# A change to a kernel

A Trainium2 kernel in raw Bass. Each change is traced through the code before it is run; then its result is given, and at the end why.

## The inputs

From the reference program:

~~~python
kernel_name = 'mk_seq_preln_d1_jaxref_r4_89ed1e'
_drawn_inputs = setup_inputs
def setup_inputs(seed: int=0):
    np.random.seed(seed)
    _w = jnp.asarray
    def _L0_attn_setup():
        import jax, jax.numpy as jnp
        import numpy as np
        ALPHA = 1.2
        A = 1.0
        BANDWIDTH = 1.0
        D_INTRINSIC = 2
        SPHERE_RADIUS = 1.0
        NUM_HEADS = 16
        HIDDEN = 256
        HEAD_DIM = HIDDEN // NUM_HEADS
        EPS = 1e-07
        def _l2norm(t):
            n = jnp.sqrt(jnp.sum(t * t, axis=-1, keepdims=True))
            return t / jnp.maximum(n, 1e-12)
        key = jax.random.key(seed)
        k1, k2, k3, k4, k5 = jax.random.split(key, 5)
        B, S = (2, 512)
        scale = 0.02
        return {'x': jax.random.normal(k1, (B, S, HIDDEN), dtype=jnp.float32), 'w_qkv': jax.random.normal(k2, (3 * HIDDEN, HIDDEN), dtype=jnp.float32) * scale, 'b_qkv': jnp.zeros((3 * HIDDEN,), dtype=jnp.float32), 'w_out': jax.random.normal(k3, (HIDDEN, HIDDEN), dtype=jnp.float32) * scale, 'b_out': jnp.zeros((HIDDEN,), dtype=jnp.float32)}
    _L0_attn_in = _L0_attn_setup()
    def _L0_ffn_setup():
        import jax, jax.numpy as jnp
        import numpy as np
        TOP_K = 2
        key = jax.random.key(seed)
        ks = jax.random.split(key, 8)
        B, S, D = (2, 512, 256)
        N_r, N_s = (16, 2)
        u = jax.random.normal(ks[0], (B, S, D), dtype=jnp.float32)
        centroids = jax.random.normal(ks[1], (N_r, D), dtype=jnp.float32)
        expert_biases = jnp.zeros((N_r,), dtype=jnp.float32)
        Wr = jax.random.normal(ks[2], (N_r, D, D), dtype=jnp.float32) * (1.0 / np.sqrt(D))
        br = jax.random.normal(ks[3], (N_r, D), dtype=jnp.float32) * 0.01
        Ws = jax.random.normal(ks[4], (N_s, D, D), dtype=jnp.float32) * (1.0 / np.sqrt(D))
        bs = jax.random.normal(ks[5], (N_s, D), dtype=jnp.float32) * 0.01
        return {'u': u, 'centroids': centroids, 'expert_biases': expert_biases, 'Wr': Wr, 'br': br, 'Ws': Ws, 'bs': bs}
    _L0_ffn_in = _L0_ffn_setup()
    _d = {'L0_attn_x': _L0_attn_in['x'], 'L0_attn_w_qkv': _L0_attn_in['w_qkv'], 'L0_attn_b_qkv': _L0_attn_in['b_qkv'], 'L0_attn_w_out': _L0_attn_in['w_out'], 'L0_attn_b_out': _L0_attn_in['b_out'], 'L0_ffn_centroids': _L0_ffn_in['centroids'], 'L0_ffn_expert_biases': _L0_ffn_in['expert_biases'], 'L0_ffn_Wr': _L0_ffn_in['Wr'], 'L0_ffn_br': _L0_ffn_in['br'], 'L0_ffn_Ws': _L0_ffn_in['Ws'], 'L0_ffn_bs': _L0_ffn_in['bs']}
    _x0 = _d['L0_attn_x']
    _d['L0_attn_x'] = jax.random.normal(jax.random.fold_in(jax.random.key(seed), 1), (2, 2048, 256), dtype=_x0.dtype)
    del _x0
    return _d
def setup_inputs(seed=0):
    import zlib
    import numpy as np
    out = dict(_drawn_inputs(seed))
    spreads = {'L0_attn_b_qkv': (0.0, 0.1),
     'L0_attn_b_out': (0.0, 0.1),
     'L0_ffn_expert_biases': (0.0, 0.8)}
    factors = {'L0_attn_w_qkv': 8.0, 'L0_ffn_br': 8.0, 'L0_ffn_bs': 8.0}
    for name, (base, spread) in spreads.items():
        noise = np.random.default_rng([zlib.crc32(name.encode()), seed]).standard_normal(out[name].shape)
        drawn = base * np.exp(spread * noise) if base else spread * noise
        out[name] = jnp.asarray(drawn.astype(out[name].dtype))
    for name, factor in factors.items():
        out[name] = (out[name] * factor).astype(out[name].dtype)
    return out
~~~

## The kernel

This version passes the check below. Parts that the changes do not touch are left out, as marked.

~~~python
import concourse.bass as bass
from concourse import mybir
from contextlib import ExitStack
def pre_ln_arccos_attention_moe_kernel(nc, x, w_qkv, b_qkv, w_out, b_out, centroids, expert_biases,
                                       Wr, br, Ws, bs, out):
    fp32 = mybir.dt.float32
    bf16 = mybir.dt.bfloat16
    ALU = mybir.AluOpType
    ACT = mybir.ActivationFunctionType
    AX = mybir.AxisListType
    B, S, D = x.shape
    P = 128
    HD = 16
    H = D // HD
    NH = B * H
    KT = S // P
    BT = KT // 2
    NB = 2 * NH
    KC = D // P
    NR = Wr.shape[0]
    NS = Ws.shape[0]
    G = 4
    NG = B * S // (G * P)
    GPB = NG // B
# ... lines 25 to 32 left out
    qk_parts = nc.dram_tensor("qk_parts", (2, 3, NH, HD, S), bf16, kind="Internal").ap()
    head_out = nc.dram_tensor("head_out", (NH, 4, 32, 512), fp32, kind="Internal").ap()
    row_scale = nc.dram_tensor("row_scale", (NH, 4, 512), fp32, kind="Internal").ap()
    NE = NR + 1
    NC = (NE + 1) // 2
    NX = NR + NS
    expert_w = nc.dram_tensor("expert_w", (NC, P, KC, 2 * D), fp32, kind="Internal").ap()
    ctx = ExitStack()
    with ctx:
        def sb(name, shape, dt):
            return ctx.enter_context(nc.sbuf_tensor(name, shape, dt))
        def pb(name, shape, dt):
            return ctx.enter_context(nc.psum_tensor(name, shape, dt))
        def sem(name):
            return ctx.enter_context(nc.semaphore(name))
        X = sb("X", [P, 2, BT, S], fp32)
        V = sb("V", [P, NH, KT, HD], fp32)
        cosc = sb("cosc", [P, 2, S], fp32)
        stacks = sb("stacks", [P, 2, 2, S], bf16)
        vp = sb("vp", [P, 4, 32], fp32)
        ncol = sb("ncol", [P, BT], fp32)
# ... lines 54 to 61 stand in the diff
        u2_t = sb("u2_t", [P, 2, KC, P], fp32)
        gate2 = sb("gate2", [P, 2, NX], fp32)
        gate2_t = sb("gate2_t", [NX, 2, P], fp32)
# ... lines 65 to 71 stand in the diff
        at = [0]
        def carve(dims, dt=fp32, parts=P):
            n = 1
            for d in dims:
                n *= d
            words = n if dt == fp32 else n // 2
            v = flat[0:parts, at[0]:at[0] + words]
            at[0] += words
            assert at[0] <= 2 * BT * S
            if dt != fp32:
                v = v.bitcast(dt)
            if len(dims) == 1:
                return v
            names = "abcd"[:len(dims)]
            return v.rearrange("p (" + " ".join(names) + ") -> p " + " ".join(names),
                               **{m: d for m, d in zip(names, dims)})
        psum = pb("psum", [P, 8, 512], fp32)
# ... lines 89 to 95 stand in the diff
        sq = [carve([2 * D]) for _ in range(2)]
        qn = [carve([2 * D]) for _ in range(2)]
        rest = [carve([2 * D]) for _ in range(2)]
        parts = [carve([3, 2 * D], bf16) for _ in range(4)]
        parts_t = [carve([12, GT], bf16) for _ in range(2)]
# ... lines 101 to 111 stand in the diff
        ssum = [carve([2 * H]) for _ in range(2)]
        norm = [carve([2 * H]) for _ in range(2)]
        rnorm = [carve([2 * H]) for _ in range(2)]
# ... lines 115 to 118 left out
        made = sem("made")
        w_in = sem("w_in")
        w_ps = sem("w_ps")
# ... lines 122 to 127 stand in the diff
        var_ok = sem("var_ok")
        sd_ok = sem("sd_ok")
# ... lines 130 to 142 left out
        pt0_ps = sem("pt0_ps")
        pt1_ps = sem("pt1_ps")
# ... lines 145 to 150 stand in the diff
            if not isinstance(value, int) or value > 0:
                engine.wait_ge(semaphore, value)
        held = sem("held")
        def hold(engine, semaphore, value):
            engine.wait_ge(semaphore, value)
            engine.sem_inc(held, 1)
        TURNS = NG // 2
        NT = NG * G
        def real(k, j):
            return not isinstance(k, int) or 0 <= 2 * G * k + j < NT
        def weight_piece(i):
# ... lines 162 to 170 left out
            return cen_t[:, :, :], bank[:, 0:KC * NR].rearrange("p (k n) -> p k n", k=KC)
        def on(stage, k, j):
            if real(k, j):
                stage(k, j)
        def slots(engine, slot):
            for j in range(2 * G):
                slot(0, j)
# ... lines 178 to 185 stand in the diff
                def load(g, m):
                    pool.dma_start(xin[m], x_rows[bass.ds(g * GT, GT), :].rearrange("(j p) d -> p j d", p=P)
                                   ).then_inc(x_in[m], 16)
                load(0, 0)
# ... lines 190 to 196 stand in the diff
                nc.gpsimd.memset(vp[:, :, :], 0.0).then_inc(made, 1)
                pool.wait_ge(made, 7)
                for m in (ident, identb):
                    nc.gpsimd.affine_select(out=m[:, :], in_=m[:, :], compare_op=ALU.not_equal, fill=1.0,
                                            base=0, pattern=[[-1, P]], channel_multiplier=1).then_inc(made, 1)
                nc.gpsimd.memset(vp[:, :, 17:18], 1.0).then_inc(made, 1)
                for e in range(NR):
                    nc.gpsimd.memset(order[:, e:e + 1], float(NR - e)).then_inc(made, 1)
                nc.gpsimd.memset(gate2[:, :, NR:NX], 1.0 / NS).then_inc(made, 1)
                with pool.Fori(1, TURNS) as k:
                    for m in range(2):
                        hold(pool, x_used, (2 * k + m - 1) * G)
                        load(2 * k + m, m)
# ... lines 210 to 223 stand in the diff
                    if wide == 2 * D:
                        sp.wait_ge(w_sb[1], 4 + c)
                    sp.dma_start(expert_w[c, :, :, 0:wide], stage[c % 2][:, :, 0:wide]).then_inc(we_out[c % 2], 16)
                def step(k, m):
                    hold(sp, pt0_ok, (2 * k + m) * G + G)
                    hold(sp, pt1_ok, (2 * k + m) * G + G)
                    for c in range(4):
                        for p in range(3):
                            dst = qk_parts[c // 2, p, bass.ds((k // (GPB // 2)) * H + c % 2 * 8, 8), :,
                                           bass.ds((k % (GPB // 2)) * 2 * GT + m * GT, GT)]
# ... lines 234 to 242 stand in the diff
            @block.scalar
            def _(act):
                for i in range(0, 8 + NE, 2):
# ... lines 246 to 248 left out
                    dst, src = weight_piece(i)
                    nc.scalar.activation(dst, src, ACT.Copy,
                                         scale=1.0 / NS if i == 5 + NE else 1.0).then_inc(w_sb[0], 1)
# ... lines 252 to 261 left out
                def squares(k, j):
# ... lines 263 to 265 left out
                    nc.scalar.activation(sq[j % 2], ps_qk[j % 2], ACT.Square).then_inc(sq_ok, 1)
# ... lines 267 to 270 left out
                def norms(k, j):
                    act.wait_ge(ss_ok, 2 * G * k + j + 1)
                    nc.scalar.activation(norm[j % 2], ssum[j % 2], ACT.Sqrt).then_inc(norm_ok, 1)
                def high(k, j):
# ... lines 275 to 277 left out
                    nc.scalar.activation(parts[j % 4][:, 0, :], qn[j % 2], ACT.Copy).then_inc(hi_ok, 1)
                def middle(k, j):
                    act.wait_ge(rest_ok, 2 * G * k + j + 1)
                    nc.scalar.activation(parts[j % 4][:, 1, :], rest[j % 2], ACT.Copy).then_inc(mid_ok, 1)
                def evacuate(k, j):
# ... lines 283 to 286 left out
                    q = j % G * P
                    nc.scalar.activation(parts_t[j // G % 2][:, 0:8, q:q + P],
# ... lines 289 to 300 stand in the diff
                copies(0, 0)
                slots(act, slot)
            @block.vector
            def _(dve):
                def statistics(k, m):
# ... lines 306 to 309 left out
                    hold(dve, dve_step, g * (G + 1) + G)
                    for j in range(G):
                        nc.vector.bn_aggr(mv[:, j, :], stats[:, j, :]).then_inc(var_ok, 1)
                def centre(k, m):
# ... lines 314 to 318 left out
                    for j in range(G):
                        nc.vector.tensor_scalar(xn[m % 2][:, j, :], xin[m % 2][:, j, :], mv[:, j, 0:1],
                                                rstd[:, j:j + 1], ALU.subtract, ALU.mult).then_inc(x_used, 1)
                def sums(k, j):
# ... lines 323 to 325 left out
                    nc.vector.reduce_sum(ssum[j % 2], sq[j % 2].rearrange("p (h d) -> p h d", d=HD),
                                         AX.X).then_inc(ss_ok, 1)
                def unit(k, j):
# ... lines 329 to 335 left out
                    nc.vector.tensor_tensor(qn[j % 2].rearrange("p (h d) -> p h d", d=HD),
                                            ps_qk[j % 2].rearrange("p (h d) -> p h d", d=HD),
                                            rnorm[j % 2].unsqueeze(2).broadcast_to([P, 2 * H, HD]),
                                            ALU.mult).then_inc(qn_ok, 1)
                def remainder(k, j):
# ... lines 341 to 343 left out
                    nc.vector.tensor_tensor(rest[j % 2], qn[j % 2], parts[j % 4][:, 0, :],
                                            ALU.subtract).then_inc(rest_ok, 1)
                def low(k, j):
                    dve.wait_ge(mid_ok, 2 * G * k + j + 1)
                    nc.vector.tensor_tensor(parts[j % 4][:, 2, :], rest[j % 2], parts[j % 4][:, 1, :],
                                            ALU.subtract).then_inc(low_ok, 1)
                def evacuate(k, j):
# ... lines 351 to 354 left out
                    nc.vector.tensor_copy(parts_t[j // G % 2][:, 8:12, q:q + P],
                                          ps_pt[1][:, 0:4 * P].rearrange("p (c n) -> p c n", c=4)
# ... lines 357 to 371 stand in the diff
                    if i >= 10 and i < 6 + NE:
                        dve.wait_ge(we_out[(i - 6) // 2 % 2], (i - 6) // 4 * 16)
                    dst, src = weight_piece(i)
                    nc.vector.tensor_copy(dst, src).then_inc(w_sb[1], 1)
                statistics(0, 0)
                centre(0, 0)
                slots(dve, slot)
# ... lines 379 to 390 stand in the diff
                            last = nc.tensor.transpose(banks[i % 2][:, kc * P:(kc + 1) * P],
                                                       w_nat[:, i, kc * P:(kc + 1) * P], ident[:, :])
                        elif i < 7 + NE:
                            nat = wr_nat[:, i - 6, :, :] if i < 6 + NR else ws_sum if i == 6 + NR else wo_nat
                            for oc in range(KC):
                                last = nc.tensor.transpose(banks[i % 2][:, (kc * KC + oc) * P:(kc * KC + oc + 1) * P],
                                                           nat[:, oc, kc * P:(kc + 1) * P], ident[:, :])
                        else:
# ... lines 399 to 404 stand in the diff
                    g = 2 * k + m
                    pe.wait_ge(x_used, g * G + G)
# ... lines 407 to 412 left out
                def project(k, j):
# ... lines 414 to 418 left out
                    q = j % G * P
                    for dst, a, b in ((ps_qk[j % 2], 0, 2 * D), (ps_v[j % 2], 2 * D, 3 * D)):
# ... lines 421 to 427 stand in the diff
                    pe.wait_ge(low_ok, t + 1)
                    for half, (ok, ps) in enumerate(((pt0_ok, pt0_ps), (pt1_ok, pt1_ps))):
                        wait(pe, ok, t)
                        for b in range(8 * half, 8 + 4 * half):
                            mm = nc.tensor.transpose(ps_pt[half][:, (b - 8 * half) * P:(b - 8 * half + 1) * P],
                                                     parts[j % 4][:, b // 4, b % 4 * P:(b % 4 + 1) * P],
                                                     identb[:, :])
                        mm.then_inc(ps, 1)
                def slot(k, j):
# ... lines 437 to 453 stand in the diff
        mult_ok = sem("mult_ok")
        atan_ok = sem("atan_ok")
# ... lines 456 to 459 left out
        sum_ps = sem("sum_ps")
# ... lines 461 to 463 left out
        LAST = NB // 4 - 1
# ... lines 465 to 470 stand in the diff
        side_scale = room[:, 3584:4096].rearrange("p (c n) -> p c n", c=KC)
# ... lines 472 to 485 left out
        s_exp, s_eq, s_first, s_left = small(NR), small(NR), small(NR), small(NR)
# ... lines 487 to 506 left out
        side_e_ps = sem("side_e_ps")
# ... lines 508 to 513 stand in the diff
            for m in range(4):
                emit(0, m)
            with engine.Fori(1, SIDE) as k:
# ... lines 517 to 520 left out
            with engine.Fori(SIDE + 1, LAST) as k:
# ... lines 522 to 525 left out
        def has(k, m):
            return not (isinstance(k, int) and 4 * k + m >= NB)
# ... lines 528 to 546 stand in the diff
                    wide = D if c == NC - 1 else 2 * D
                    sp.dma_start(w_ring[c % 3][:, :, 0:wide], expert_w[c, :, :, 0:wide]).then_inc(side_w[c % 3], 16)
                def side_rows(k):
                    t2 = k - SIDE
                    if not isinstance(k, int) or k > SIDE:
                        hold(sp, side_u_ps, t2)
                        hold(sp, side_out, t2 * 16)
                    q = bass.ds((t2 % 2) * 2 * P, 2 * P)
                    for c in range(KC):
                        sp.dma_start(side_raw[:, c, :], head_out[c * 8:(c + 1) * 8, bass.ds(t2 // 2, 1), 0:HD, q].rearrange(
                            "h o r s -> (h o) r s")).then_inc(side_in, 16)
                        sp.dma_start(side_scale[:, c, :],
                                     row_scale[c * 8:(c + 1) * 8, bass.ds(t2 // 2, 1), q].broadcast_to(
                                         [8, HD, 2 * P])).then_inc(side_in, 16)
                    sp.dma_start(rows2[:, :, :], x_rows[bass.ds(t2 * 2 * P, 2 * P), :].rearrange(
                        "(j p) d -> p j d", p=P)).then_inc(side_in, 16)
                def side_before(k, m):
                    if m == 0 and isinstance(k, int) and k == SIDE:
                        sp.wait_ge(head_stored, H * 16)
                        for dst, r in ((side_den, HD), (side_nrow, HD + 1)):
# ... lines 567 to 576 left out
                def side_after(k, m):
# ... lines 578 to 580 left out
                    if m == 3:
                        for c in range(CH2 + 3, NC):
                            side_chunk(k, c)
                        if not (isinstance(k, int) and k == LAST):
                            for c in range(3):
                                side_chunk(k + 1, c)
                        hold(sp, side_e_ok, (k - SIDE + 1) * 2 * NE)
                        sp.dma_start(out_rows[bass.ds((k - SIDE) * 2 * P, 2 * P), :].rearrange(
                            "(j p) d -> p j d", p=P), rows2[:, :, :]).then_inc(side_out, 16)
                def emit(k, m, side=False):
# ... lines 591 to 600 stand in the diff
                        sp.dma_start(head_out[bass.ds(head, 1)].rearrange("o j r s -> (o j r) s"),
# ... lines 602 to 609 stand in the diff
            @block.tensor
            def _(pe):
                def cosines(dst, m, i, q0, n):
                    buf = m // 2 % 2
                    keys = (m % 2 * BT + i) * P
                    return nc.tensor.matmul(dst, stacks[:, 1, buf, keys:keys + P],
                                            stacks[:, 0, buf, q0:q0 + n], start=True, stop=True)
                def clip(k, m, i):
                    for j in range(4):
                        wait(pe, clip_ok, ((4 * k + m) * BT + i) * 4 + j - 1)
                        cosines(ps_clip[j % 2], m, i, j * 512, 512).then_inc(clip_ps, 1)
                def mult(k, m, i):
                    for j in range(4):
                        wait(pe, mult_ok, ((4 * k + m) * BT + i) * 4 + j - 1)
                        cosines(ps_mult[j % 2], m, i, j * 512, 512).then_inc(mult_ps, 1)
                def add(k, m, i):
                    t = (4 * k + m) * BT + i
# ... lines 627 to 629 left out
                    for j in range(4):
                        mm = nc.tensor.matmul(ps_sum[32 * j:32 * j + 32, :], vp[:, i % 4, :],
# ... lines 632 to 634 left out
                    mm.then_inc(sum_ps, 1)
                def side_chunks(k, a, b):
                    for c in range(a, b):
                        pe.wait_ge(side_w[c % 3], ((k - SIDE) * 3 + c // 3 + 1) * 16)
                        wide = D if c == NC - 1 else 2 * D
                        for h in range(2):
                            wait(pe, side_e_ok, (k - SIDE) * 2 * NE + (4 * c + 2 * h - 2 if c else h - 1))
                            dst = ps_side[h][:, 0:wide]
                            for kc in range(KC):
                                mm = nc.tensor.matmul(dst, u2_t[:, h, kc, :], w_ring[c % 3][:, kc, 0:wide],
                                                      start=(kc == 0), stop=(kc == KC - 1 and wide == 2 * D))
                            if wide == D:
                                mm = nc.tensor.matmul(dst, gate2_t[:, h, :], be_rows[:, :], start=False, stop=True)
                            mm.then_inc(side_e_ps, 1)
                def side_work(k, m):
                    t2 = k - SIDE
                    if m == 0:
                        pe.wait_ge(side_attn, t2 + 1)
                        for h in range(2):
                            dst = ps_misc[:, h * D:(h + 1) * D]
# ... lines 655 to 661 stand in the diff
                        for h in range(2):
                            for c in range(KC):
                                mm = nc.tensor.transpose(ps_misc[:, (h * KC + c) * P:(h * KC + c + 1) * P],
                                                         side_u[:, h, c * P:(c + 1) * P], ident[:, :])
                        mm.then_inc(side_u_ps, 1)
                        pe.wait_ge(side_ut, t2 + 1)
                        for h in range(2):
# ... lines 669 to 675 stand in the diff
                        for h in range(2):
                            mm = nc.tensor.transpose(ps_misc[0:NX, h * P:(h + 1) * P], gate2[:, h, :], ident[:, :])
                        mm.then_inc(side_g_ps, 1)
                        side_chunks(k, 0, CH2)
                    if m == 3:
                        pe.wait_ge(side_gt, t2 + 1)
                        side_chunks(k, CH2, NC)
                def emit(k, m, side=False):
                    if m % 2 == 0 and has(k, m + 2):
                        pe.wait_ge(stack_in, (2 * k + m // 2 + 2) * LOADS)
                    for i in range(BT // 2):
# ... lines 687 to 693 left out
                    if has(k, m + 1):
                        for i in range(BT):
# ... lines 696 to 701 left out
                pe.wait_ge(stack_in, 2 * LOADS)
# ... lines 703 to 709 left out
            def _(dve):
                def clip(k, m, i):
                    t = (4 * k + m) * BT + i
                    wait(dve, square_ok, t - 1)
                    for j in range(4):
                        dve.wait_ge(clip_ps, t * 4 + j + 1)
                        nc.vector.tensor_scalar(cosc[:, i % 2, j * 512:(j + 1) * 512], ps_clip[j % 2],
                                                -CLIP, CLIP, ALU.max, ALU.min).then_inc(clip_ok, 1)
                def mult(k, m, i):
# ... lines 719 to 721 left out
                    for j in range(4):
                        dve.wait_ge(mult_ps, t * 4 + j + 1)
                        part = X[:, m % 2, i, j * 512:(j + 1) * 512]
                        nc.vector.tensor_tensor(part, ps_mult[j % 2], part, ALU.mult).then_inc(mult_ok, 1)
                def values(k, m, i):
                    t = (4 * k + m) * BT + i
                    dve.wait_ge(score_ok, t + 1)
                    wait(dve, sum_ps, t - 3)
                    nc.vector.reciprocal(vp[:, i % 4, HD:HD + 1], ncol[:, i:i + 1]).then_inc(nc_ok, 1)
                    dve.wait_ge(nc_ok, t + 1)
                    nc.vector.tensor_scalar(vp[:, i % 4, 0:HD],
                                            V[:, bass.ds(2 * k + m // 2, 1), m % 2 * BT + i, :].rearrange(
                                                "p o d -> p (o d)"),
                                            vp[:, i % 4, HD:HD + 1], None, ALU.mult).then_inc(vp_ok, 1)
# ... lines 736 to 761 left out
                def side_normal(k):
# ... lines 763 to 768 left out
                    for h in range(2):
                        nc.vector.tensor_scalar(side_u[:, h, :], rows2[:, h, :], s_mean[:, h, 0:1],
                                                s_inv[:, h:h + 1], ALU.subtract, ALU.mult).then_inc(side_u_ok, 1)
# ... lines 772 to 779 left out
                    nc.vector.tensor_tensor(s_exp, logits, spread(s_top), ALU.subtract).then_inc(side_l_ok, 1)
                def spread(v):
                    return v.unsqueeze(2).broadcast_to([P, 2, NR])
                def side_choose(k):
# ... lines 784 to 798 left out
                    nc.vector.tensor_tensor(gate2[:, :, 0:NR], s_exp, s_first, ALU.mult).then_inc(side_gate, 1)
# ... lines 800 to 802 left out
                def side_gather(k, a, b):
                    t2 = k - SIDE
                    for c in range(a, b):
                        for h in range(2):
                            dve.wait_ge(side_e_ps, t2 * 2 * NC + 2 * c + h + 1)
# ... lines 808 to 826 left out
                def emit(k, m, side=False):
# ... lines 828 to 844 left out
                    if m % 2 == 1:
                        head = 2 * k + m // 2
                        dve.wait_ge(sum_ps, (head + 1) * KT)
                        wait(dve, head_stored, head * 16)
                        nc.vector.tensor_copy(evac[:, :], ps_sum).then_inc(sum_ok, 1)
                    if side:
# ... lines 851 to 853 left out
                        if m == 3 and isinstance(k, int) and k == SIDE:
                            assert steps[0] == SCALE_STEPS + PAIR_STEPS
                for i in range(BT):
                    clip(0, 0, i)
                for i in range(BT):
# ... lines 859 to 862 left out
            def _(pool):
                def square(k, m, i):
                    t = (4 * k + m) * BT + i
                    pool.wait_ge(clip_ok, t * 4 + 4)
                    wait(pool, sum_ps, t - 2 * BT + 1)
                    nc.gpsimd.tensor_tensor(X[:, m % 2, i, :], cosc[:, i % 2, :], cosc[:, i % 2, :],
                                            ALU.mult).then_inc(square_ok, 1)
                def emit(k, m, side=False):
                    if has(k, m + 2):
                        for i in range(BT):
# ... lines 873 to 879 stand in the diff
                def tiles(m, a, b):
                    return X[:, m % 2, a:b, :]
                def sines(k, m):
                    n = 4 * k + m
                    for i in range(2):
                        act.wait_ge(square_ok, n * BT + (i + 1) * 4)
                        own = tiles(m, 4 * i, 4 * i + 4)
                        nc.scalar.activation(own, own, ACT.Ln, bias=one_c, scale=-1.0).then_inc(log_ok, 1)
                    for a, b in zip(RECIP_STARTS, RECIP_STARTS[1:] + (BT,)):
# ... lines 889 to 891 left out
                    for i in range(4):
                        act.wait_ge(mult_ok, (n * BT + 2 * i + 2) * 4)
                        own = tiles(m, 2 * i, 2 * i + 2)
                        nc.scalar.activation(own, own, ACT.Arctan).then_inc(atan_ok, 1)
                def scores(k, m):
# ... lines 897 to 902 left out
                    for i in range(BT):
                        act.wait_ge(log2_ok, n * 2 + i // 4 + 1)
                        nc.scalar.activation(X[:, m % 2, i, :], X[:, m % 2, i, :], ACT.Exp, scale=POWER,
                                             accum_out=ncol[:, i:i + 1]).then_inc(score_ok, 1)
                def emit(k, m, side=False):
# ... lines 908 to 913 left out
                    if side and m == 2:
                        act.wait_ge(side_l_ok, k - SIDE + 1)
# ... lines 916 to 925 stand in the diff
        raw = carve([KC, GT])
        scale_b = carve([KC, GT])
# ... lines 928 to 931 left out
        acc = [carve([D]) for _ in range(2)]
        u_t = [carve([KC, P]) for _ in range(2)]
        gate = [carve([NX]) for _ in range(2)]
        gate_t = [carve([P], parts=NX) for _ in range(2)]
# ... lines 936 to 941 left out
        expd = carve([NR])
        esum = carve([1])
        resum = carve([1])
        prob = carve([NR])
        m1 = carve([1])
        t1 = carve([NR])
        w1 = carve([1])
        f1 = carve([NR])
        p2 = carve([NR])
        m2 = carve([1])
        t2 = carve([NR])
        w2 = carve([1])
        f2 = carve([NR])
# ... lines 955 to 961 stand in the diff
        scale_out = sem("scale_out")
# ... lines 963 to 973 left out
        l_ps = sem("l_ps")
# ... lines 975 to 983 left out
        def blocks(engine, emit):
            emit(0)
            with engine.Fori(1, GPB - 1) as k:
                emit(k)
            emit(GPB - 1)
        def final(k, j):
            return isinstance(k, int) and k == GPB - 1 and j == G - 1
        with nc.Block() as block:
            @block.gpsimd
            def _(pool):
                for g in gate:
                    nc.gpsimd.memset(g[:, NR:NX], 1.0 / NS).then_inc(t_made, 1)
            @block.sync
# ... lines 997 to 1004 stand in the diff
                def load_raw(k):
                    for c in range(KC):
                        heads = slice(H + c * 8, H + c * 8 + 8)
                        sp.dma_start(raw[:, c, :], head_out[heads, bass.ds(k, 1), 0:HD, :].rearrange(
                            "h o r s -> (h o) r s")).then_inc(raw_in, 16)
                        sp.dma_start(scale_b[:, c, :], row_scale[heads, bass.ds(k, 1), :].broadcast_to(
                            [8, HD, 512])).then_inc(raw_in, 16)
                def load_x(k):
                    sp.dma_start(xres, x_rows[bass.ds((k + GPB) * GT, GT), :].rearrange("(j p) d -> p j d", p=P)
                                 ).then_inc(xres_in, 16)
                def store(k, j):
                    hold(sp, e_ok, (k * G + j + 1) * NE)
                    sp.dma_start(out_rows[bass.ds(((k + GPB) * G + j) * P, P), :], acc[j % 2]).then_inc(rows_out, 16)
                    hold(sp, rows_out, (k * G + j + 1) * 16)
                def emit(k):
                    last = isinstance(k, int) and k == GPB - 1
                    if not last:
                        hold(sp, attn_ok, k * KC + KC)
                        load_raw(k + 1)
                    for j in range(G):
                        store(k, j)
                        if j == G - 2 and not last:
                            hold(sp, x1_ok, (k + 1) * G)
# ... lines 1028 to 1032 left out
            def _(pe):
                pe.wait_ge(t_in, NC * 16)
                pe.wait_ge(t_made, 2)
                def y(k, j):
                    t = k * G + j
                    if j == 0:
                        pe.wait_ge(attn_ok, k * KC + KC)
                    wait(pe, x1_ok, t)
# ... lines 1041 to 1047 stand in the diff
                    pe.wait_ge(u_ok, t + 1)
                    wait(pe, ut_ok, t)
                    for c in range(KC):
                        mm = nc.tensor.transpose(ps_u[:, c * P:(c + 1) * P], u[:, c * P:(c + 1) * P], ident[:, :])
                    mm.then_inc(u_ps, 1)
                def logits(k, j):
                    t = k * G + j
                    pe.wait_ge(ut_ok, t + 1)
# ... lines 1056 to 1062 stand in the diff
                    wait(pe, gt_ok, t)
                    nc.tensor.transpose(ps_g[0:NX, 0:P], gate[j % 2], ident[:, :]).then_inc(g_ps, 1)
                def experts(k, j, c):
                    wait(pe, e_ok, (k * G + j) * NE + (-3, -1, 0, 2, 4, 6, 8, 10, 12)[c])
                    wide = 2 * D if c < NR // 2 else D
                    dst = ps_e[c % 3][:, 0:wide]
                    for kc in range(KC):
                        mm = nc.tensor.matmul(dst, u_t[j % 2][:, kc, :], we_t[c][:, kc, :],
                                              start=(kc == 0), stop=(kc == KC - 1 and wide == 2 * D))
                    if wide == D:
                        pe.wait_ge(gt_ok, k * G + j + 1)
                        mm = nc.tensor.matmul(dst, gate_t[j % 2], be_rows[:, :], start=False, stop=True)
                    mm.then_inc(e_ps, 1)
# ... lines 1076 to 1099 left out
            def _(act):
# ... lines 1101 to 1109 left out
                def exps(k, j):
                    act.wait_ge(top_ok, k * G + j + 1)
                    nc.scalar.activation(expd, ps_l, ACT.Exp, bias=neg_top, accum_out=esum).then_inc(exp_ok, 1)
# ... lines 1113 to 1127 left out
            def _(dve):
# ... lines 1129 to 1145 left out
                def residual(k, j):
# ... lines 1147 to 1150 left out
                    nc.vector.tensor_tensor(x1, ps_y[:, 0:D], xres[:, j, :], ALU.add).then_inc(x1_ok, 1)
                    dve.wait_ge(x1_ok, t + 1)
                    link(nc.vector.bn_stats(stat, x1))
                    dve.sem_inc(held, 1)
                    nc.vector.bn_aggr(mean, stat).then_inc(var2_ok, 1)
                def centred(k, j):
# ... lines 1157 to 1160 left out
                    nc.vector.tensor_scalar(u, x1, mean[:, 0:1], rdev, ALU.subtract, ALU.mult).then_inc(u_ok, 1)
# ... lines 1162 to 1164 left out
                def highest(k, j):
                    dve.wait_ge(l_ps, k * G + j + 1)
                    link(nc.vector.reduce_max(top, ps_l, AX.X))
                    nc.vector.tensor_scalar(neg_top, top, -1.0, None, ALU.mult).then_inc(top_ok, 1)
                def choose(k, j):
# ... lines 1170 to 1183 left out
                    nc.vector.tensor_tensor(gate[j % 2][:, 0:NR], prob, f2, ALU.mult).then_inc(gate_ok, 1)
# ... lines 1185 to 1253 left out
~~~

## The check

Each version is built for the chip and then run in the instruction-level simulator with its race detector on. The run must end, and the outputs must be finite and agree with the reference within bounds. A version can fail by a data race, a semaphore race, a deadlock, NaN or inf, wrong values, a read of memory that it has not written, or a refusal by the build. The simulator fills memory that was never written with NaN and refuses most reads of bytes that still belong to an earlier tile.

## Change 1, to the kernel above

~~~diff
--- before.py
+++ after.py
@@ -54,8 +54,9 @@
         evac = sb("evac", [P, 512], fp32)
         wo_t = sb("wo_t", [P, KC, D], fp32)
         cen_t = sb("cen_t", [P, KC, NR], fp32)
-        bo_row = sb("bo_row", [1, D], fp32)
-        eb_row = sb("eb_row", [1, NR], fp32)
+        NBIAS = 4 * D + NR
+        bias3 = sb("bias3", [3, NBIAS], bf16)
+        ones3 = sb("ones3", [3, P], bf16)
         be_rows = sb("be_rows", [NX, D], fp32)
         order = sb("order", [P, NR], fp32)
         rows2 = sb("rows2", [P, 2, D], fp32)
@@ -65,7 +66,6 @@
         small2 = sb("small2", [P, 256], fp32)
         ident = sb("ident", [P, P], fp32)
         identb = sb("identb", [P, P], bf16)
-        ones = sb("ones", [1, P], fp32)
         consts = sb("consts", [P, 4], fp32)
         one_c, theta_c, eps_c = consts[:, 0:1], consts[:, 1:2], consts[:, 2:3]
         flat = X[:, :, :, :].rearrange("p a b c -> p (a b c)")
@@ -89,7 +89,8 @@
         banks = [psum[:, i, :] for i in range(8)]
         w_nat = carve([6, D])
         w_t = carve([KC, 3 * D])
-        bq_row = carve([3 * D], parts=1)
+        bias_row = carve([NBIAS], parts=1)
+        bias_part = [carve([NBIAS], bf16, parts=1) for _ in range(3)]
         xin = [carve([G, D]) for _ in range(2)]
         xn = [carve([G, D]) for _ in range(2)]
         xn_t = [carve([KC, GT]) for _ in range(2)]
@@ -101,11 +102,11 @@
         stats = carve([G, 6])
         mv = carve([G, 2])
         wr_nat = carve([NR, KC, D])
-        wo_nat = carve([KC, D])
-        cen_nat = carve([D], parts=NR)
+        cen_nat = evac[0:NR, 0:D]
         spare = cosc[:, :, :].rearrange("p a b -> p (a b)")
         ws_nat = spare[:, 0:NS * KC * D].rearrange("p (e c d) -> p e c d", e=NS, c=KC)
         ws_sum = spare[:, NS * KC * D:(NS + 1) * KC * D].rearrange("p (c d) -> p c d", c=KC)
+        wo_nat = spare[:, (NS + 1) * KC * D:(NS + 2) * KC * D].rearrange("p (c d) -> p c d", c=KC)
         stage = [spare[:, 2048 + 1024 * i:3072 + 1024 * i].rearrange("p (k n) -> p k n", k=KC) for i in range(2)]
         sd = carve([G])
         rstd = carve([G])
@@ -122,6 +123,9 @@
         w_sb = [sem(f"w_sb{i}") for i in range(2)]
         e_in = sem("e_in")
         ws_ok = sem("ws_ok")
+        b_in = sem("b_in")
+        bias_ok = sem("bias_ok")
+        b3_in = sem("b3_in")
         we_out = [sem(f"we_out{i}") for i in range(2)]
         x_in = [sem(f"x_in{m}") for m in range(2)]
         x_used = sem("x_used")
@@ -145,6 +149,7 @@
         pt0_ok = sem("pt0_ok")
         pt1_ok = sem("pt1_ok")
         parts_out = [sem(f"parts_out{m}") for m in range(2)]
+        stack_in = sem("stack_in")
         dve_step = sem("dve_step")
         un_step = sem("un_step")
         def wait(engine, semaphore, value):
@@ -178,8 +183,21 @@
             with engine.Fori(1, TURNS - 1) as k:
                 for j in range(2 * G):
                     slot(k, j)
-            for j in range(2 * G + 4):
+            for j in range(2 * G + 3):
                 slot(TURNS - 1, j)
+        def load_stacks(sp, k, h):
+            head, buf = 2 * k + h, h % 2
+            row = 0
+            for part, times in ((0, 3), (1, 3), (2, 2)):
+                for _ in range(times):
+                    sp.dma_start(stacks[row:row + HD, 0, buf, :],
+                                 qk_parts[0, part, bass.ds(head, 1), :, :].rearrange("o d s -> (o d) s")
+                                 ).then_inc(stack_in, 16)
+                    row += HD
+            for row, n in ((0, 3), (3, 3), (6, 2)):
+                sp.dma_start(stacks[row * HD:(row + n) * HD, 1, buf, :],
+                             qk_parts[1, 0:n, bass.ds(head, 1), :, :].rearrange("p o d s -> (p o) d s")
+                             ).then_inc(stack_in, 16)
         with nc.Block() as block:
             @block.gpsimd
             def _(pool):
@@ -190,7 +208,7 @@
                 load(1, 1)
                 nc.gpsimd.memset(ident[:, :], 0.0).then_inc(made, 1)
                 nc.gpsimd.memset(identb[:, :], 0.0).then_inc(made, 1)
-                nc.gpsimd.memset(ones[:, :], 1.0).then_inc(made, 1)
+                nc.gpsimd.memset(ones3[:, :], 1.0).then_inc(made, 1)
                 nc.gpsimd.memset(one_c, 1.0).then_inc(made, 1)
                 nc.gpsimd.memset(theta_c, 1.0 + PI / 2).then_inc(made, 1)
                 nc.gpsimd.memset(eps_c, LN_EPS).then_inc(made, 1)
@@ -210,14 +228,16 @@
             @block.sync
             def _(sp):
                 sp.dma_start(w_nat, w_qkv.rearrange("(c p) d -> p c d", p=P)).then_inc(w_in, 16)
-                sp.dma_start(bq_row, b_qkv.rearrange("(a n) -> a n", a=1)).then_inc(w_in, 16)
+                for a, b, src in ((0, 3 * D, b_qkv), (3 * D, 4 * D, b_out), (4 * D, NBIAS, expert_biases)):
+                    sp.dma_start(bias_row[:, a:b], src.rearrange("(a n) -> a n", a=1)).then_inc(b_in, 16)
                 for dst, src in ((ws_nat.rearrange("p e c d -> p (e c) d"), Ws.rearrange("e (c p) d -> p (e c) d", p=P)),
                                  (wr_nat.rearrange("p e c d -> p (e c) d"), Wr.rearrange("e (c p) d -> p (e c) d", p=P)),
                                  (wo_nat, w_out.rearrange("(c p) d -> p c d", p=P)), (cen_nat, centroids),
-                                 (bo_row[:, :], b_out.rearrange("(a n) -> a n", a=1)),
-                                 (eb_row[:, :], expert_biases.rearrange("(a n) -> a n", a=1)),
                                  (be_rows[0:NR, :], br), (be_rows[NR:NX, :], bs)):
                     sp.dma_start(dst, src).then_inc(e_in, 16)
+                sp.wait_ge(bias_ok, 5)
+                for i in range(3):
+                    sp.dma_start(bias3[i:i + 1, :], bias_part[i]).then_inc(b3_in, 16)
                 for c in range(NC):
                     wide = D if c == NC - 1 else 2 * D
                     sp.wait_ge(w_sb[0], 4 + c)
@@ -234,9 +254,13 @@
                             sp.dma_start(dst, parts_t[m][:, p * 4 + c, :]).then_inc(parts_out[m], 16)
                 for m in range(2):
                     step(0, m)
-                with sp.Fori(1, TURNS) as k:
+                with sp.Fori(1, TURNS - 1) as k:
                     for m in range(2):
                         step(k, m)
+                step(TURNS - 1, 0)
+                for h in range(2):
+                    load_stacks(sp, 0, h)
+                step(TURNS - 1, 1)
                 for m in range(2):
                     sp.wait_ge(parts_out[m], TURNS * 192)
                     sp.wait_ge(we_out[m], (NC + 1 - m) // 2 * 16)
@@ -289,12 +313,12 @@
                                          ps_pt[0].rearrange("p (c n) -> p c n", c=8), ACT.Copy).then_inc(pt0_ok, 1)
                 def slot(k, j):
                     on(squares, k, j)
+                    on(norms, k, j)
+                    on(high, k, j - 1)
+                    on(middle, k, j - 2)
+                    on(evacuate, k, j - 3)
                     if j % G == 0 and real(k, j + G):
                         deviations(k, j // G + 1)
-                    on(norms, k, j - 1)
-                    on(high, k, j - 2)
-                    on(middle, k, j - 3)
-                    on(evacuate, k, j - 4)
                     if j % G == 2 and real(k, j + G - 2):
                         copies(k, j // G + 1)
                 deviations(0, 0)
@@ -357,15 +381,22 @@
                                           ).then_inc(pt1_ok, 1)
                 def slot(k, j):
                     on(sums, k, j)
+                    on(unit, k, j)
+                    on(remainder, k, j - 1)
+                    on(low, k, j - 2)
+                    on(evacuate, k, j - 3)
                     if j % G == 0 and real(k, j + G):
                         statistics(k, j // G + 1)
-                    on(unit, k, j - 1)
-                    on(remainder, k, j - 2)
-                    on(low, k, j - 3)
                     if j % G == 1 and real(k, j + G - 1):
                         centre(k, j // G + 1)
-                    on(evacuate, k, j - 4)
-                dve.wait_ge(e_in, 8 * 16)
+                dve.wait_ge(b_in, 48)
+                for i in range(3):
+                    nc.vector.tensor_copy(bias_part[i], bias_row).then_inc(bias_ok, 1)
+                    dve.wait_ge(bias_ok, 2 * i + 1)
+                    if i < 2:
+                        nc.vector.tensor_tensor(bias_row, bias_row, bias_part[i], ALU.subtract).then_inc(bias_ok, 1)
+                        dve.wait_ge(bias_ok, 2 * i + 2)
+                dve.wait_ge(e_in, 6 * 16)
                 nc.vector.tensor_tensor(ws_sum, ws_nat[:, 0, :, :], ws_nat[:, 1, :, :], ALU.add).then_inc(ws_ok, 1)
                 for i in range(1, 8 + NE, 2):
                     dve.wait_ge(w_ps, i + 1)
@@ -379,12 +410,12 @@
             @block.tensor
             def _(pe):
                 pe.wait_ge(made, 11 + NR)
-                pe.wait_ge(w_in, 32)
+                pe.wait_ge(w_in, 16)
                 for i in range(8 + NE):
                     if i >= 2:
                         pe.wait_ge(w_sb[i % 2], i // 2)
                     if i == 6:
-                        pe.wait_ge(e_in, 8 * 16)
+                        pe.wait_ge(e_in, 6 * 16)
                         pe.wait_ge(ws_ok, 1)
                     for kc in range(KC):
                         if i < 6:
@@ -399,6 +430,7 @@
                             last = nc.tensor.transpose(banks[i % 2][:, kc * NR:(kc + 1) * NR],
                                                        cen_nat[:, kc * P:(kc + 1) * P], ident[0:NR, 0:NR])
                     last.then_inc(w_ps, 1)
+                pe.wait_ge(b3_in, 48)
                 pe.wait_ge(w_sb[0], (9 + NE) // 2)
                 pe.wait_ge(w_sb[1], (8 + NE) // 2)
                 def rows_t(k, m):
@@ -421,7 +453,7 @@
                         for c in range(KC):
                             nc.tensor.matmul(dst, xn_t[j // G][:, c, q:q + P], w_t[:, c, a:b],
                                              start=(c == 0), stop=False)
-                        mm = nc.tensor.matmul(dst, ones[0:1, :], bq_row[0:1, a:b], start=False, stop=True)
+                        mm = nc.tensor.matmul(dst, ones3[:, :], bias3[:, a:b], start=False, stop=True)
                     mm.then_inc(qk_ps, 1)
                 def parts_rows(k, j):
                     t = 2 * G * k + j
@@ -437,17 +469,17 @@
                     on(project, k, j)
                     if j % G == 2 and real(k, j + G - 2):
                         rows_t(k, j // G + 1)
-                    on(parts_rows, k, j - 4)
+                    on(parts_rows, k, j - 3)
                 rows_t(0, 0)
                 slots(pe, slot)
         nc.disable_value_cache = True
         ps_sum = banks[0]
         ps_clip = banks[1:3]
         ps_mult = banks[3:5]
-        stack_in = sem("stack_in")
         clip_ps = sem("clip_ps")
         clip_ok = sem("clip_ok")
         square_ok = sem("square_ok")
+        first_ok = sem("first_ok")
         log_ok = sem("log_ok")
         recip_ok = sem("recip_ok")
         mult_ps = sem("mult_ps")
@@ -465,6 +497,9 @@
         SIDE = (LAST + 1) // 2
         assert B == 2 and LAST + 1 - SIDE == KT // 2
         room = V[:, 0:H, :, :].rearrange("p a b c -> p (a b c)")
+        at[0] = 0
+        we_t = [carve([KC, D if c == NC - 1 else 2 * D]) for c in range(NC)]
+        assert at[0] <= BT * S
         w_ring = [room[:, i * 1024:(i + 1) * 1024].rearrange("p (k n) -> p k n", k=KC) for i in range(3)]
         side_den, side_nrow, side_scl = (room[0:4 * H, i * 512:(i + 1) * 512] for i in range(3))
         side_raw = room[:, 3072:3584].rearrange("p (c n) -> p c n", c=KC)
@@ -508,6 +543,7 @@
         side_e_ok = sem("side_e_ok")
         side_out = sem("side_out")
         side_step = sem("side_step")
+        t_in = sem("t_in")
         BEFORE, AFTER = (4, 5), (6, 7)
         RECIP_STARTS = (0, 1, 2, 4, 6)
         def periods(engine, emit):
@@ -528,19 +564,6 @@
         with nc.Block() as block:
             @block.sync
             def _(sp):
-                def load(k, h):
-                    head, buf = 2 * k + h, h % 2
-                    row = 0
-                    for part, times in ((0, 3), (1, 3), (2, 2)):
-                        for _ in range(times):
-                            sp.dma_start(stacks[row:row + HD, 0, buf, :],
-                                         qk_parts[0, part, bass.ds(head, 1), :, :].rearrange("o d s -> (o d) s")
-                                         ).then_inc(stack_in, 16)
-                            row += HD
-                    for row, n in ((0, 3), (3, 3), (6, 2)):
-                        sp.dma_start(stacks[row * HD:(row + n) * HD, 1, buf, :],
-                                     qk_parts[1, 0:n, bass.ds(head, 1), :, :].rearrange("p o d s -> (p o) d s")
-                                     ).then_inc(stack_in, 16)
                 def side_chunk(k, c):
                     if c >= 3 or not isinstance(k, int) or k > SIDE:
                         hold(sp, side_e_ok, (k - SIDE) * 2 * NE + (4 * (c - 2) if c >= 3 else (-6, -2, 0)[c]))
@@ -591,10 +614,14 @@
                     n = 4 * k + m
                     if side:
                         side_before(k, m)
+                    if isinstance(k, int) and n == NB - 1:
+                        sp.wait_ge(sum_ps, (NB - 1) * BT)
+                        for c in range(NC):
+                            sp.dma_start(we_t[c], expert_w[c, :, :, 0:D if c == NC - 1 else 2 * D]).then_inc(t_in, 16)
                     if m % 2 == 0:
                         if has(k, m + 4):
                             hold(sp, mult_ok, (n + 2) * 4 * BT)
-                            load(k, m // 2 + 2)
+                            load_stacks(sp, k, m // 2 + 2)
                     else:
                         head = 2 * k + m // 2
                         hold(sp, sum_ok, head + 1)
@@ -602,8 +629,6 @@
                                      evac[:, :]).then_inc(head_stored, 16)
                     if side:
                         side_after(k, m)
-                load(0, 0)
-                load(0, 1)
                 periods(sp, emit)
                 sp.wait_ge(head_stored, NH * 16)
                 sp.wait_ge(side_out, KT // 2 * 16)
@@ -655,7 +680,7 @@
                             for c in range(KC):
                                 nc.tensor.matmul(dst, side_raw[:, c, h * P:(h + 1) * P], wo_t[:, c, :],
                                                  start=(c == 0), stop=False)
-                            mm = nc.tensor.matmul(dst, ones[0:1, :], bo_row[0:1, :], start=False, stop=True)
+                            mm = nc.tensor.matmul(dst, ones3[:, :], bias3[:, 3 * D:4 * D], start=False, stop=True)
                         mm.then_inc(side_y, 1)
                     if m == 1:
                         pe.wait_ge(side_u_ok, (t2 + 1) * 2)
@@ -669,7 +694,7 @@
                             dst = ps_misc[:, h * NR:(h + 1) * NR]
                             for c in range(KC):
                                 nc.tensor.matmul(dst, u2_t[:, h, c, :], cen_t[:, c, :], start=(c == 0), stop=False)
-                            mm = nc.tensor.matmul(dst, ones[0:1, :], eb_row[0:1, :], start=False, stop=True)
+                            mm = nc.tensor.matmul(dst, ones3[:, :], bias3[:, 4 * D:NBIAS], start=False, stop=True)
                         mm.then_inc(side_l_ps, 1)
                     if m == 2:
                         pe.wait_ge(side_gate, t2 + 1)
@@ -873,7 +898,11 @@
                             square(k, m + 2, i)
                 for m in range(2):
                     for i in range(BT):
-                        square(0, m, i)
+                        if m == 0 and i % 2 == 1:
+                            pool.wait_ge(first_ok, i // 2 + 1)
+                            pool.sem_inc(square_ok, 1)
+                        else:
+                            square(0, m, i)
                 periods(pool, emit)
             @block.scalar
             def _(act):
@@ -916,10 +945,12 @@
                         nc.scalar.activation(s_exp, s_exp, ACT.Exp).then_inc(side_exp, 1)
                     if has(k, m + 1):
                         sines(k, m + 1)
+                for i in range(1, BT, 2):
+                    act.wait_ge(clip_ok, i * 4 + 4)
+                    nc.scalar.activation(X[:, 0, i, :], cosc[:, i % 2, :], ACT.Square).then_inc(first_ok, 1)
                 sines(0, 0)
                 periods(act, emit)
-        at[0] = 0
-        we_t = [carve([KC, D if c == NC - 1 else 2 * D]) for c in range(NC)]
+        at[0] = (KC * NC * 2 - KC) * D
         den = carve([512], parts=4 * H)
         nrow = carve([512], parts=4 * H)
         scl = carve([512], parts=4 * H)
@@ -955,7 +986,6 @@
         ps_e = banks[0:3]
         ps_y, ps_u, ps_l, ps_g = banks[3], banks[4], banks[5], banks[6]
         ps_l = ps_l[:, 0:NR]
-        t_in = sem("t_in")
         t_sums = sem("t_sums")
         t_made = sem("t_made")
         scale_ok = sem("scale_ok")
@@ -997,8 +1027,6 @@
             def _(sp):
                 for dst, r in ((den, HD), (nrow, HD + 1)):
                     sp.dma_start(dst, head_out[H:NH, :, r, :].rearrange("h j s -> (h j) s")).then_inc(t_sums, 16)
-                for c in range(NC):
-                    sp.dma_start(we_t[c], expert_w[c, :, :, 0:D if c == NC - 1 else 2 * D]).then_inc(t_in, 16)
                 sp.wait_ge(scale_ok, 1)
                 sp.dma_start(row_scale[H:NH, :, :].rearrange("h j s -> (h j) s"), scl).then_inc(scale_out, 16)
                 sp.wait_ge(scale_out, 16)
@@ -1041,7 +1069,7 @@
                     for c in range(KC):
                         nc.tensor.matmul(ps_y[:, 0:D], attn[:, c, j * P:(j + 1) * P], wo_t[:, c, :],
                                          start=(c == 0), stop=False)
-                    nc.tensor.matmul(ps_y[:, 0:D], ones[0:1, :], bo_row[0:1, :], start=False,
+                    nc.tensor.matmul(ps_y[:, 0:D], ones3[:, :], bias3[:, 3 * D:4 * D], start=False,
                                      stop=True).then_inc(y_ps, 1)
                 def u_rows(k, j):
                     t = k * G + j
@@ -1056,7 +1084,7 @@
                     wait(pe, exp_ok, t)
                     for c in range(KC):
                         nc.tensor.matmul(ps_l, u_t[j % 2][:, c, :], cen_t[:, c, :], start=(c == 0), stop=False)
-                    nc.tensor.matmul(ps_l, ones[0:1, :], eb_row[0:1, :], start=False, stop=True).then_inc(l_ps, 1)
+                    nc.tensor.matmul(ps_l, ones3[:, :], bias3[:, 4 * D:NBIAS], start=False, stop=True).then_inc(l_ps, 1)
                 def gates(k, j):
                     t = k * G + j
                     pe.wait_ge(gate_ok, t + 1)
~~~

### Trace

1. Hunks in order.
- Buffers: `bo_row`, `eb_row`, `ones` go; `bias3` [3,1040] bf16 and `ones3` [3,128] bf16 come.
- Carve: `bq_row` is replaced by `bias_row` plus three `bias_part`; `cen_nat` moves to `evac`, `wo_nat` to `cosc`.
- New semaphores `b_in`, `bias_ok`, `b3_in`, `first_ok`; `stack_in` and `t_in` are created earlier.
- `slots` loses one tail slot; `load_stacks` is hoisted and called in the first block.
- Sync loads biases separately; `e_in` expects 96, `w_in` 16.
- Scalar, Vector and Tensor slots run one slot tighter.
- Bias matmuls use K=3 bf16.
- `we_t` is loaded at the end of the second block into the first half of `X`.
- Scalar takes odd squares of tile set 0; Pool forwards them with `pool.sem_inc(square_ok, 1)`.

2. Space. Does the carve fit 2·8·2048 = 32768 words? `w_nat` 1536, `w_t` 1536, `bias_row` 1040 and three parts of 520 give 5672. `xin`, `xn`, `xn_t` add 2048 each: 11816. `sq`, `qn`, `rest`: 14888. `parts` 3072, `parts_t` 6144: 24104. `stats`, `mv`, `wr_nat`: 32328. `sd`, `rstd`, `ssum`, `norm`, `rnorm`: 32528. That leaves 240 words; lines 115 to 118 are not printed. The named SBUF tensors come to 131072 + 32768 + 16384 + 16384 plus 15264 for the small ones = 211872 bytes, against about 212,800 usable. Both fit.

3. Relocated weights. `wo_nat` covers `spare` words 1536 to 2048, between `ws_sum` (1024 to 1536) and `stage` (from 2048), so it overlaps neither. `cen_nat` is 16×256 of `evac`, which is written next in the second block. Both loads still raise `e_in`: six DMAs, 96, matching both waits.

4. Bias split. Is each residue visible before its use? Copy raises `bias_ok` to 1, wait 1; subtract to 2, wait 2; then 3, 4, 5, each waited. Sync stores after `sp.wait_ge(bias_ok, 5)`. Tensor waits `b3_in` 48, and `ones3` is covered by `made`. Three bf16 parts hold the fp32 bias. Slices 0:512, 512:768, 768:1024 and 1024:1040 match the load offsets. The operands are both bf16, K=3, into fp32 PSUM with `start=False`.

5. Slots. The last trip covers j = 0 to 10, so j−3 reaches 7. `unit(j)` overwrites `qn[j%2]`; its reader `remainder(j-2)` ran in slot j−1 after `hi_ok`. `remainder(j)` overwrites `rest` in slot j+1, after `low(j-2)` in slot j, which waited for `mid_ok`. `high(j)` writes a part in slot j+1, after Scalar's `evacuate(j-4)` in slot j−1. For a cycle: Vector `unit(j)` needs `norms(j)`, which needs `sums(j)`, all in slot j and in that order; `parts_rows(j-3)` needs `low(j-3)` from slot j−1. `statistics`, `deviations`, `centre` and `copies` come after evacuations whose Tensor producers do not need them. No cycle appears.

6. Early stacks. Heads 0 and 1 are batch 0, written in turns 0 and 1. Are those DMA writes complete after `step(3,0)`? That step waits `pt0_ok` 28, hence evacuations through group 6. Reusing `parts_t[0]` in turn 2 needs turn 1 of m=0 out, and reusing `parts_t[1]` in turn 2 needs turn 1 of m=1 out. The waits stand in lines 283 to 286 and 351 to 354, not printed, so this rests on them. Eleven DMAs per head match the former `load`. Tensor waits `2 * LOADS` before use.

7. `we_t`. Nine chunks take 8·1024 + 512 = 8704 words, inside `X[:, 0]` (16384). At n = 63 the wait `sum_ps >= 504` covers every `add` through n = 62, the last user of that half; n = 63 uses `X[:, 1]`. Does the wait cause a hang? The next `hold(sp, sum_ok, 32)` already needed 512 sums at the same place, so it adds no dependence. Tensor waits `t_in` 144 in the last block, and later carving starts at (36−2)·256 = 8704.

8. Odd squares. First, liveness: `clip(0,0,7)` needs `square_ok` 6, which needs Pool's forward of tile 5, which needs `first_ok` 3, which needs `clip_ok` 24 from tile 5. It proceeds.

9. Does each count still mean that tile is done? `clip` guards `cosc[:, i % 2, ...]` with `wait(dve, square_ok, t - 1)`. For t = 2 the value is 1, meant to say that tile 0's Pool square has finished reading `cosc[:, 0]`. Pool issues `square(0,0,0)` with `.then_inc(square_ok, 1)`, then `pool.wait_ge(first_ok, 1)` and `pool.sem_inc(square_ok, 1)`. The second increment is not attached to an engine instruction. The Trainium skill's PSUM page puts semaphore operations among sequencer-only instructions: the sequencer waits for earlier instructions to be dispatched, not completed.

10. Does `first_ok` order it anyway? `first_ok` 1 comes from Scalar after `clip_ok` 8, i.e. after Vector's `clip(1)`, which has no dependence on Pool. Nothing therefore orders the forwarded increment behind the square of tile 0. The wait for 1 can be met by either. The timing is not comfortable: on the GPSIMD page a two-input fp32 operation of 2048 elements takes 4497 ns; four PSUM clips of 512 (about 658 ns each) plus a 1.9 µs Scalar square come to about 4.5 µs.

11. The next trips. For t = 4 the value is 3, meant as tiles 0, 1, 2; tile 3's forward can supply the third while `square(0,0,2)` still reads `cosc[:, 0]`. For t = 6 the same holds with tile 4. If the wrong increment is counted, Vector overwrites `cosc` under Pool's read, so a data race follows. For t = 3 the value 2 needs tile 0 and tile 1, since Pool issues tile 2's square only after tile 1's forward and it cannot finish before tile 0's; that one is sound. From tile set 1 onwards all increments are attached to squares.

12. Weighing. Most of the rest closes on a printed line; some waits, the `parts_out` ones among them, are not printed. The open place is `square_ok`: an attached and a detached increment that nothing orders, both able to meet one Vector wait. Should the checker hold semaphore operations in order behind Pool's completed work, the version would pass; the code supplies no wait that does so. The forecast is a semaphore race on `square_ok`, with the `cosc` overwrite as its consequence.

Verdict before the run: it fails with a semaphore race (chance of passing: 46 in 100).

### Result

The version failed with a semaphore race.

~~~text
SemaphoreRace: Pool (I-27196) increments semaphore 142:square_ok from 1 to 2 and is not ordered after DVE (I-13540)'s wait for it >= 1, which can be met by Pool (I-27194) (incremented it to 1) and also by this update: on hardware the wait may pass after either.
~~~

## Why change 1 failed

Another version passed the same check. Against the failing version:

~~~diff
--- before.py
+++ after.py
@@ -479,7 +479,6 @@
         clip_ps = sem("clip_ps")
         clip_ok = sem("clip_ok")
         square_ok = sem("square_ok")
-        first_ok = sem("first_ok")
         log_ok = sem("log_ok")
         recip_ok = sem("recip_ok")
         mult_ps = sem("mult_ps")
@@ -896,13 +895,9 @@
                     if has(k, m + 2):
                         for i in range(BT):
                             square(k, m + 2, i)
-                for m in range(2):
-                    for i in range(BT):
-                        if m == 0 and i % 2 == 1:
-                            pool.wait_ge(first_ok, i // 2 + 1)
-                            pool.sem_inc(square_ok, 1)
-                        else:
-                            square(0, m, i)
+                hold(pool, square_ok, BT)
+                for i in range(BT):
+                    square(0, 1, i)
                 periods(pool, emit)
             @block.scalar
             def _(act):
@@ -945,9 +940,9 @@
                         nc.scalar.activation(s_exp, s_exp, ACT.Exp).then_inc(side_exp, 1)
                     if has(k, m + 1):
                         sines(k, m + 1)
-                for i in range(1, BT, 2):
+                for i in range(BT):
                     act.wait_ge(clip_ok, i * 4 + 4)
-                    nc.scalar.activation(X[:, 0, i, :], cosc[:, i % 2, :], ACT.Square).then_inc(first_ok, 1)
+                    nc.scalar.activation(X[:, 0, i, :], cosc[:, i % 2, :], ACT.Square).then_inc(square_ok, 1)
                 sines(0, 0)
                 periods(act, emit)
         at[0] = (KC * NC * 2 - KC) * D
~~~

The message's rule: an update that could also meet a wait must be ordered after that wait or after the increments that the wait counted. I-27194 takes `square_ok` to 1 and I-27196 takes it from 1 to 2. Likely these are Pool's `square(0, 0, 0)` with its attached `.then_inc(square_ok, 1)`, and `pool.sem_inc(square_ok, 1)` for tile 1. The DVE wait for 1 is likely `wait(dve, square_ok, t - 1)` at t = 2, which guards the overwrite of `cosc[:, 0]`.

`pool.wait_ge(first_ok, i // 2 + 1)` asks only for Scalar's square of tile 1, which needs `clip_ok` 8 and nothing from Pool. The Trainium skill's PSUM page says a sequencer-only instruction waits for earlier ones to be dispatched, not completed. The increment can therefore land first, and the wait passes while Pool still reads tile 0.

The repair has Scalar do all eight squares of set 0, each with an attached `.then_inc(square_ok, 1)`; Scalar is strict FIFO, so count n means n tiles done. `hold(pool, square_ok, BT)` keeps Pool's increments behind the eighth. This cures the fault. In the first kernel every increment was attached to a Pool square.

By that page a chip is exposed too: Vector could overwrite `cosc` under Pool's read. Whether the timing lands there was not run.

The trace in hindsight. The forecast was right. Steps 9 and 10 decided it: the wait value 1 at t = 2, the detached increment, and `first_ok` giving no order behind tile 0's square. The message shows that same step from 1 to 2. Step 11's list for t = 4 and t = 6 holds, but leaves out t = 8: `square_ok` 7 can be met by tile 7's forward while tile 6's square runs. Step 6 rested on `parts_out` waits that are left out; step 2 could not count lines 115 to 118. The passing version keeps the bias, stack and `we_t` changes, so their doubts are settled for the simulator only. Step 12's doubt, whether the checker orders a detached increment behind Pool's work, is settled: it does not.

To carry over. When part of an engine's work moves to another engine and a bare `sem_inc` stands in for the missing increment, check that it is ordered behind the attached increments still running, or behind the waits that count them, since it can supply a count meant for them.
